# A change to a kernel

A Trainium2 kernel in raw Bass. Each change is traced through the code before it is run; then its result is given, and at the end why.

## The inputs

The reference program's inputs, by name, type and shape:

~~~text
x: float32 [3125, 256]
src: int32 [50000]
dst: int32 [50000]
edge_type_8: int32 [50000]
L0_gnn_W: float32 [8, 256, 256]
L0_gnn_W_root: float32 [256, 256]
L0_gnn_bias: float32 [256]
L0_ffn_Wr: float32 [256, 8]
L0_ffn_br: float32 [8]
L0_ffn_ln_g: float32 [8, 256]
L0_ffn_ln_b: float32 [8, 256]
L0_ffn_W1: float32 [8, 256, 1024]
L0_ffn_b1: float32 [8, 1024]
L0_ffn_W2: float32 [8, 1024, 256]
L0_ffn_b2: float32 [8, 256]
~~~

## The kernel

This version passes the check below. Parts that the changes do not touch are left out, as marked.

~~~python
from contextlib import ExitStack
import concourse.bass as bass
from concourse import mybir
P = 128
F32, F16 = mybir.dt.float32, mybir.dt.float16
I32, U32 = mybir.dt.int32, mybir.dt.uint32
ALU = mybir.AluOpType
ACT = mybir.ActivationFunctionType
AX = mybir.AxisListType
ENG = mybir.EngineType
ds = bass.ds
W_SCALE = 64.0
Y_SCALE = 16.0
INV_SCALE = 16384.0
EPS = 1e-5
# ... lines 16 to 18 left out
def wait_from_first(eng, sem, value):
    if not (isinstance(value, int) and value <= 0):
        eng.wait_ge(sem, value)
def build(nc, a, out):
    N, D = a["x"].shape
    E = a["src"].shape[0]
    R = a["L0_gnn_W"].shape[0]
    NX = a["L0_ffn_Wr"].shape[1]
    H = a["L0_ffn_W1"].shape[2]
    NT = ceil_div(N, P)
    LAST = N - (NT - 1) * P
    ET = ceil_div(E, P)
    EC = ceil_div(ET, P)
    KC = D // P
    HC = H // P
# ... lines 34 to 37 left out
    PW = max(COUNT_STEPS * NT, PAIRS + UNROLL)
    PW = ceil_div(PW, UNROLL) * UNROLL
    DUMMY = NT
    ST = (2 * N) // P + NX
# ... lines 42 to 44 left out
    xn_table = nc.dram_tensor("xn_table", (NT * P, D), F32).ap()
    with ExitStack() as whole:
        def sem(name):
            return whole.enter_context(nc.semaphore(name))
        def sb(name, shape, dt, ctx=whole):
            return ctx.enter_context(nc.sbuf_tensor(name, shape, dt))
        def ps(name, ctx, shape=(P, 512), dt=F32):
            return ctx.enter_context(nc.psum_tensor(name, list(shape), dt))
        ident = sb("ident", [P, P], F32)
# ... lines 54 to 58 left out
        br_row = sb("br_row", [P, NX], F32)
        wr = sb("wr", [P, KC, NX], F32)
        acc = sb("acc", [P, NT + 1, D], F32)
        G0, B0, B10 = 0, KC * NX, 2 * KC * NX
        rows_loaded = sem("rows_loaded")
        consts_ready, steps = sem("consts_ready"), sem("dve_steps")
        done_steps = [0]
        def link(dve, ins):
            done_steps[0] += 1
            ins.then_inc(steps, 1)
            dve.wait_ge(steps, done_steps[0])
        def inverse_of_root(dve, result, root, value):
            link(dve, nc.vector.reciprocal(result[:], root[:]))
            link(dve, nc.vector.tensor_tensor(result[:], result[:], value[:], ALU.mult))
            link(dve, nc.vector.tensor_tensor(root[:], root[:], result[:], ALU.add))
            link(dve, nc.vector.tensor_scalar(root[:], root[:], 0.5, None, ALU.mult))
            link(dve, nc.vector.reciprocal(result[:], root[:]))
        dst_rel = sb("dst_rel", [P, PW], F32)
# ... lines 77 to 82 left out
        with ExitStack() as to2:
# ... lines 84 to 89 left out
            with ExitStack() as s1:
# ... lines 91 to 106 left out
                last = sb("last", [P, EC], F32, s1)
# ... lines 108 to 120 left out
                stats = sb("stats", [P, NT, 6], F32, s1)
                mv = sb("mv", [P, NT, 2], F32, s1)
                var_eps = sb("var_eps", [P, NT], F32, s1)
                std = sb("std", [P, NT], F32, s1)
                rstd = sb("rstd", [P, NT], F32, s1)
                var_ready, root_ready = sem("var_ready"), sem("root_ready")
# ... lines 127 to 140 left out
                with nc.Block() as block:
# ... lines 142 to 179 left out
                    def _(pool):
# ... lines 181 to 194 left out
                        pool.affine_select(out=ident[:], in_=ones[:], compare_op=ALU.is_equal, fill=0.0,
                                           base=0, pattern=[[-1, P]], channel_multiplier=1).then_inc(consts_ready, 1)
                        pool.affine_select(out=ident_h[:], in_=ones[:], compare_op=ALU.is_equal, fill=0.0,
                                           base=0, pattern=[[-1, P]], channel_multiplier=1).then_inc(consts_ready, 1)
                        pool.affine_select(out=lower[:], in_=ones[:], compare_op=ALU.is_gt, fill=0.0,
                                           base=0, pattern=[[1, P]], channel_multiplier=-1).then_inc(consts_ready, 1)
                    @block.vector
                    def _(dve):
# ... lines 203 to 229 left out
                        for c in range(EC):
                            V.tensor_scalar(off_f[:, c, :], ones[:], offset[:, c:c + 1], None, ALU.mult)
                            ins = V.tensor_scalar(before_end[:, c, :], iota_pair[:], end_v[:, c:c + 1], None, ALU.is_lt)
# ... lines 233 to 237 left out
                        for t in range(NT):
                            ins = V.bn_stats(stats[:, t, :], xs[:, t, :])
                        link(dve, ins)
                        for t in range(NT):
                            ins = V.bn_aggr(mv[:, t, :], stats[:, t, :])
# ... lines 243 to 264 left out
                    def _(pe):
# ... lines 266 to 273 left out
                        for t, p in ((off_f, p_off), (dst_f, p_dst), (seg_f, p_seg), (typ_f, p_typ)):
                            for c in range(EC):
                                mm = pe.matmul(p[:, 0:PW], t[:, c, :], pair_hot[:, c, :],
                                               start=(c == 0), stop=(c == EC - 1))
                            mm.then_inc(pair_cols_ready, 1)
            with ExitStack() as s2:
# ... lines 280 to 287 left out
                p_turn = ps("p_turn", s2, (P, 1024), F16)
# ... lines 289 to 292 left out
                turned, xt_ready = sem("turned"), sem("xt_ready")
# ... lines 294 to 310 left out
                with nc.Block() as block:
                    @block.tensor
                    def _(pe):
                        def turn(t, par):
                            pe.wait_ge(lo_split, t + 1)
                            wait_from_first(pe, xt_ready, t)
                            for n in range(2 * KC):
                                part, c = divmod(n, KC)
                                mm = pe.transpose(p_turn[:, n * P:(n + 1) * P],
                                                  parts[:, par, part, c * P:(c + 1) * P], ident_h[:])
                            mm.then_inc(turned, 1)
                        def tick(t, half, par):
                            if is_tile(t + 1):
                                turn(t + 1, 1 - par)
                            pe.wait_ge(xt_ready, t + 1)
                            for q in range(NY + 1):
                                lo, hi = q * 512, min((q + 1) * 512, (R + 1) * D)
                                if q < NY:
                                    o = p_y[q][:, :]
                                    wait_from_first(pe, y_lo, NY * t + (q + 1 - NY))
                                else:
                                    o = p_root[:, 0:D]
                                    wait_from_first(pe, root_kept, t)
                                terms = [(xp, wp, c) for c in range(KC) for xp, wp in ((0, wgh), (0, wgl), (1, wgh))]
                                for n, (xp, wp, c) in enumerate(terms):
                                    mm = pe.matmul(o, xt[:, par, (xp * KC + c) * P:(xp * KC + c + 1) * P], wp[:, c, lo:hi],
                                                   start=(n == 0), stop=(n == len(terms) - 1))
                                mm.then_inc(y_made if q < NY else root_made, 1)
                            nos = nc.values_load_multi_w_load_instructions(
                                blk[0:1, ds(t * CS, CS)], engines=(ENG.PE,), min_val=0, max_val=DUMMY,
                                skip_runtime_bounds_check_because="clamped to DUMMY on chip")[1]
                            pe.wait_ge(rels_set, t + 1)
                            pe.wait_ge(hots_made, t + 1)
                            for j in range(CS):
                                mm = pe.matmul(p_cnt[:, ds(nos[j] * R, R)], hot[:, par, j, :], rel_now[:, par, j, :],
                                               start=False, stop=isinstance(t, int) and t * CS + j == NT * CS - 1)
                            mm.then_inc(counts_made, 1)
# ... lines 348 to 351 left out
                    def _(act):
# ... lines 353 to 359 left out
                        def tick(t, half, par):
                            if is_tile(t + 2):
                                split_hi(t + 2, par)
                            if is_tile(t + 1):
                                keep_turned(t + 1, 1 - par)
                            wait_from_first(act, counts_made, t - 1)
                            nc.scalar.activation(rel_now[:, par, :, :], rel_hot[:, ds(t * CS, CS), :], ACT.Copy
                                                 ).then_inc(rels_set, 1)
                            wait_from_first(act, y_stored[par], 16 * half)
                            for q in range(NY):
                                act.wait_ge(y_made, NY * t + (q + 1))
                                nc.scalar.activation(ystage[:, par, 2 * q:2 * q + 2, 0, :],
                                                     p_y[q][:, :].rearrange("p (r d) -> p r d", d=D),
                                                     ACT.Copy, scale=Y_SCALE / W_SCALE).then_inc(y_hi, 1)
# ... lines 374 to 378 left out
                    def _(sp):
                        def tick(t, half, par):
                            sp.wait_ge(y_lo, NY * t + NY)
                            row = y_rows[t, :, :] if isinstance(t, int) else \
                                y_rows[ds(t, 1), :, :].rearrange("a p d -> (a p) d")
                            sp.dma_start(row, ystage[:, par, :, :, :].rearrange("p r i d -> p (r i d)")
                                         ).then_inc(y_stored[par], 16)
                        over_tiles(sp, tick)
                        sp.wait_ge(y_stored[0], 16 * ((NT + 1) // 2))
                        sp.wait_ge(y_stored[1], 16 * (NT // 2))
                    @block.vector
                    def _(dve):
                        V = nc.vector
                        def split_lo(t, par):
                            dve.wait_ge(hi_split, t + 1)
                            wait_from_first(dve, turned, t - 1)
                            V.tensor_tensor(parts[:, par, 1, :], tile_of(xs, t), parts[:, par, 0, :],
                                            ALU.subtract).then_inc(lo_split, 1)
                        def tick(t, half, par):
                            if is_tile(t + 2):
                                split_lo(t + 2, par)
                            wait_from_first(dve, counts_made, t - 1)
                            V.tensor_tensor(hot[:, par, :, :], iota_h[:].unsqueeze(1).to_broadcast([P, CS, P]),
                                            dst_rel[:, ds(t * CS, CS)].unsqueeze(2).to_broadcast([P, CS, P]),
                                            ALU.is_equal).then_inc(hots_made, 1)
                            for q in range(NY):
                                dve.wait_ge(y_hi, NY * t + (q + 1))
                                V.scalar_tensor_tensor(ystage[:, par, 2 * q:2 * q + 2, 1, :],
                                                       p_y[q][:, :].rearrange("p (r d) -> p r d", d=D), Y_SCALE / W_SCALE,
                                                       ystage[:, par, 2 * q:2 * q + 2, 0, :],
                                                       ALU.mult, ALU.subtract).then_inc(y_lo, 1)
                            dve.wait_ge(root_made, t + 1)
                            V.scalar_tensor_tensor(tile_of(acc, t), p_root[:, 0:D], 1.0 / W_SCALE, bias_row[:],
                                                   ALU.mult, ALU.add).then_inc(root_kept, 1)
                        dve.wait_ge(rows_loaded, 48)
# ... lines 414 to 425 left out
        with ExitStack() as s3:
            U = UNROLL
            PIECE = H // 2
# ... lines 429 to 475 left out
            with nc.Block() as block:
                @block.sync
                def _(sp):
                    def unit(kind, i):
                        for piece in range(2):
                            wait_from_first(sp, w_lo, 2 * (i + kind * UNITS) + (piece - 1))
                            if kind == 0:
                                source = w1_src[ds(i, 1), :, piece * PIECE:(piece + 1) * PIECE].rearrange("a k h -> (a k) h")
                            else:
                                q = HC // 4
                                source = w2_src[ds(i, 1), :, piece * q:(piece + 1) * q, :].rearrange("a k q d -> (a k) q d")
                            sp.dma_start(staged(kind, piece), source).then_inc(w_loaded[piece], 16)
# ... lines 488 to 493 left out
                def _(pool):
                    def tick(g, half, par, kind, i):
                        if is_group(g):
                            pool.wait_ge(idx_set, g + 1)
                            for j in range(U):
                                if j % 2 == 0:
                                    wait_from_first(pool, summed, g * U + (j + 2 - 2 * U))
                                    pool.sem_inc(gather_clear)
                                pool.indirect_dma_start(
                                    out=gathered[:, par, j, :, :].rearrange("p i d -> p (i d)"), out_offset=None,
                                    in_=y_table[:, :], in_offset=bass.IndirectOffsetOnAxis(ap=idx_now[:, par, j:j + 1], axis=0),
                                ).then_inc(rows_in[par], 16)
                    over_groups(pool, tick)
                @block.scalar
                def _(act):
                    def set_idx(g, half, par):
                        if is_group(g):
                            wait_from_first(act, rows_in[par], 16 * U * half)
                            nc.scalar.activation(idx_now[:, par, :], row_idx[:, ds(g * U, U)], ACT.Copy).then_inc(idx_set, 1)
# ... lines 513 to 517 left out
                    def hot_hi(g, par):
                        if is_group(g):
                            act.wait_ge(weighed, g + 1)
                            wait_from_first(act, summed, g * U - U)
                            for j in range(U):
                                ins = nc.scalar.activation(hot_w[:, par, 0, j, :], hot[:, par, j, :], ACT.Copy,
                                                           scale=weight[:, par, j, 0:1])
                            ins.then_inc(hots_hi, 1)
                    def w_hi_part(kind, i, piece):
                        if kind is not None:
                            act.wait_ge(w_loaded[piece], 16 * (i + kind * UNITS) + 16)
                            nc.scalar.activation(w_part(kind, i, piece, 0), staged(kind, piece),
                                                 ACT.Copy, scale=W_SCALE).then_inc(w_hi, 1)
                    def tick(g, half, par, kind, i):
                        if not isinstance(g, int) or g >= 2:
                            set_idx(g, half, par)
                        w_hi_part(kind, i, 0)
                        hot_hi(g - 1, 1 - par)
                        keep_turned(g, par)
                        w_hi_part(kind, i, 1)
# ... lines 538 to 541 left out
                def _(pe):
                    def turn(g, par):
                        if is_group(g):
                            pe.wait_ge(hots3, 4 * g + 4)
                            wait_from_first(pe, hots_kept, g - 1)
                            for j in range(U):
                                mm = pe.transpose(p_hot[par][:, j * P:(j + 1) * P], hot[:, par, j, :], ident_h[:])
                            mm.then_inc(hots_turned, 1)
                    def lookup(g, par):
                        if is_group(g):
# ... lines 552 to 554 left out
                            for j in range(U):
                                mm = pe.matmul(p_inv[par][:, j * 2 * R:(j + 1) * 2 * R], hot_t[:, par, j * P:(j + 1) * P],
                                               inv_parts[:, ds(nos[j], 1), :, :].rearrange("p a i r -> p (a i r)"),
                                               start=True, stop=True)
                            mm.then_inc(inv_found, 1)
                    def sum_pairs(g, half, par, js):
                        if is_group(g):
# ... lines 562 to 565 left out
                            for j in js:
                                wait_from_first(pe, added, g * U + (j - 3))
                                for n, (hp, yp) in enumerate(((0, 0), (0, 1), (1, 0))):
                                    mm = pe.matmul(p_sum[j % 4][:, 0:D], hot_w[:, par, hp, j, :], gathered[:, par, j, yp, :],
                                                   start=(n == 0), stop=(n == 2))
                                mm.then_inc(summed, 1)
                    def tick(g, half, par, kind, i):
                        sum_pairs(g - 2, half - 1, par, range(0, U // 2))
                        turn(g, par)
                        sum_pairs(g - 2, half - 1, par, range(U // 2, U))
                        lookup(g, par)
                    over_groups(pe, tick)
                @block.vector
                def _(dve):
                    V = nc.vector
                    def add(g, j, nos):
                        if is_group(g):
                            dve.wait_ge(summed, g * U + (j + 1))
                            wait_from_first(dve, added, g * U + j)
                            here = acc[:, ds(nos[j], 1), :].rearrange("p a d -> p (a d)")
                            V.scalar_tensor_tensor(here, p_sum[j % 4][:, 0:D], 1.0 / (Y_SCALE * INV_SCALE), here,
                                                   ALU.mult, ALU.add).then_inc(added, 1)
                    QUARTER = U // 4
                    def one_hots(g, par, quarter):
                        if is_group(g):
# ... lines 591 to 594 left out
                            V.tensor_tensor(hot[:, par, at, :], iota_h[:].unsqueeze(1).to_broadcast([P, QUARTER, P]),
                                            dst_rel[:, ds(g * U + at.start, QUARTER)].unsqueeze(2).to_broadcast([P, QUARTER, P]),
                                            ALU.is_equal).then_inc(hots3, 1)
                    def pick(g, par):
                        if is_group(g):
                            dve.wait_ge(inv_found, g + 1)
                            wait_from_first(dve, weighed, g)
                            V.tensor_tensor(picked[:], p_inv[par][:, 0:U * 2 * R].rearrange("p (u i r) -> p u i r", u=U, r=R),
                                            rel_hot[:, ds(g * U, U), :].unsqueeze(2).to_broadcast([P, U, 2, R]),
                                            ALU.mult).then_inc(picks_made, 1)
# ... lines 605 to 608 left out
                    def hot_lo(g, par, quarter):
                        if is_group(g):
# ... lines 611 to 614 left out
                            V.tensor_tensor(hot_w[:, par, 1, at, :], hot[:, par, at, :],
                                            weight[:, par, at, 1].unsqueeze(2).to_broadcast([P, QUARTER, P]),
                                            ALU.mult).then_inc(hots_lo, 1)
                    def w_lo_part(kind, i, piece):
                        if kind is not None:
                            dve.wait_ge(w_hi, 2 * (i + kind * UNITS) + (piece + 1))
                            V.scalar_tensor_tensor(w_part(kind, i, piece, 1), staged(kind, piece), W_SCALE,
                                                   w_part(kind, i, piece, 0), ALU.mult, ALU.subtract).then_inc(w_lo, 1)
                    def tick(g, half, par, kind, i):
                        nos = blocks(g - 2, ENG.DVE) if is_group(g - 2) else None
                        one_hots(g, par, 0)
                        add(g - 2, 0, nos)
                        pick(g - 1, 1 - par)
                        one_hots(g, par, 1)
                        add(g - 2, 1, nos)
                        weigh(g - 1, 1 - par)
                        one_hots(g, par, 2)
                        add(g - 2, 2, nos)
                        one_hots(g, par, 3)
                        for j in range(3, 7):
                            add(g - 2, j, nos)
                            hot_lo(g - 1, 1 - par, j - 3)
                            if j == 4:
                                w_lo_part(kind, i, 0)
                        add(g - 2, 7, nos)
                        w_lo_part(kind, i, 1)
                    over_groups(dve, tick)
        logits = sb("logits", [P, NT, NX], F32)
        slot_read = sb("slot_read", [P, ST], F32)
        slot_add = sb("slot_add", [P, ST], F32)
        slot_w = sb("slot_w", [P, ST], F32)
        tile_expert = sb("tile_expert", [P, ST], I32)
        b2_rows = sb("b2_rows", [P, NX, D], F32)
        b2_loaded = sem("b2_loaded")
        TG = 5
        NG = NT // TG
        assert NT == TG * NG and NG % 2 == 1 and NG >= 3
        def over_pairs(eng, count, tick):
            tail = 2 + count % 2
            tick(0, 0, 0)
            tick(1, 0, 1)
            if count - tail > 2:
                with eng.Fori(0, (count - tail - 2) // 2) as i:
                    tick(2 * i + 2, i + 1, 0)
                    tick(2 * i + 3, i + 1, 1)
            for i in range(max(2, count - tail), count):
                tick(i, i // 2, i % 2)
# ... lines 662 to 756 stand in the diff
                                wait_from_first(act, tile_logit, TG * g)
# ... lines 758 to 776 stand in the diff
                            if t + 1 < TG:
# ... lines 778 to 788 stand in the diff
            iota_e, iota_slot = arr("iota_e", [NX]), arr("iota_slot", [ST])
            hot_k = [arr(f"hot_k{k}", [NT, NX]) for k in range(2)]
            top = [arr(f"top{k}", [NT]) for k in range(2)]
            lower_than, cand, rest = (arr(n, [NT, NX]) for n in ("lower_than", "cand", "rest"))
            which, gap, ratio, one_more = (arr(n, [NT]) for n in ("which", "gap", "ratio", "one_more"))
            wk = arr("wk", [2, NT])
            valid, far, tok1 = (arr(n, [NT]) for n in ("valid", "far", "tok1"))
            chosen, both, scan0, scan1, place = (arr(n, [NT, NX]) for n in ("chosen", "both", "scan0", "scan1", "place"))
            fill, tiles_f, begin_e, end_e, base_e = (arr(n, [NX]) for n in ("fill", "tiles_f", "begin_e", "end_e", "base_e"))
            fill_i, tiles_i = arr("fill_i", [NX], I32), arr("tiles_i", [NX], I32)
            where = [arr(f"where{k}", [NT]) for k in range(2)]
            where_i, tile_i = arr("where_i", [2, NT], I32), arr("tile_i", [2, NT], I32)
            slot_tile, slot_row = arr("slot_tile", [2, NT]), arr("slot_row", [2, NT])
            ended, expert_f = arr("ended", [ST, NX]), arr("expert_f", [ST])
            row_hot, tile_vals = arr("row_hot", [2, P]), arr("tile_vals", [2, 2, ST])
            trash, unused = arr("trash", [1]), arr("unused", [ST])
            p_rank, p_tot, p_slot = ps("p_rank", s4b), ps("p_tot", s4b), ps("p_slot", s4b)
            iotas_ready, gap_ready, ratio_ready = sem("iotas_ready"), sem("gap_ready"), sem("ratio_ready")
            chosen_ready, ranks_ready = sem("chosen_ready"), sem("ranks_ready")
            vals_ready, vals_used = sem("vals_ready"), sem("vals_used")
            with nc.Block() as block:
                @block.gpsimd
                def _(pool):
                    imp = dict(allow_small_or_imprecise_dtypes=True)
                    pool.iota(iota_e[:], [[1, NX]], base=0, channel_multiplier=0, **imp).then_inc(iotas_ready, 1)
                    pool.iota(iota_slot[:], [[1, ST]], base=0, channel_multiplier=0, **imp).then_inc(iotas_ready, 1)
                    pool.iota(trash[:], [[0, 1]], base=N + 1, channel_multiplier=1, **imp).then_inc(iotas_ready, 1)
                @block.scalar
                def _(act):
                    act.wait_ge(gap_ready, 1)
                    nc.scalar.activation(ratio[:], gap[:], ACT.Exp).then_inc(ratio_ready, 1)
                @block.tensor
                def _(pe):
                    pe.wait_ge(chosen_ready, 1)
                    flat = chosen[:].rearrange("p t e -> p (t e)")
                    pe.matmul(p_rank[:, 0:NT * NX], lower[:], flat, start=True, stop=True)
                    pe.matmul(p_tot[:, 0:NT * NX], ones[:], flat, start=True, stop=True).then_inc(ranks_ready, 1)
                    def add_tile(t):
                        for k in range(2):
                            pe.wait_ge(vals_ready, 2 * t + (k + 1))
                            pe.matmul(p_slot[:, 0:2 * ST], row_hot[:, k, :], tile_vals[:, k, :, :].rearrange("p a s -> p (a s)"),
                                      start=(isinstance(t, int) and t + k == 0),
                                      stop=(isinstance(t, int) and t + k == NT)).then_inc(vals_used, 1)
# ... lines 832 to 836 left out
                def _(dve):
                    V = nc.vector
                    grid = [P, NT, NX]
                    def per_tile(ap):
                        return ap.unsqueeze(2).to_broadcast(grid)
                    def per_expert(ap):
                        return ap.unsqueeze(1).to_broadcast(grid)
                    dve.wait_ge(iotas_ready, 3)
                    for k, source in enumerate((logits, rest)):
                        link(dve, V.tensor_reduce(top[k][:], source[:], AX.X, ALU.max))
                        link(dve, V.tensor_tensor(lower_than[:], source[:], per_tile(top[k][:]), ALU.is_lt))
                        link(dve, V.scalar_tensor_tensor(cand[:], lower_than[:], 99.0, per_expert(iota_e[:]), ALU.mult, ALU.add))
                        link(dve, V.tensor_reduce(which[:], cand[:], AX.X, ALU.min))
                        link(dve, V.tensor_tensor(hot_k[k][:], per_expert(iota_e[:]), per_tile(which[:]), ALU.is_equal))
                        if k == 0:
                            link(dve, V.scalar_tensor_tensor(rest[:], hot_k[0][:], -1.0e30, logits[:], ALU.mult, ALU.add))
                    V.tensor_tensor(gap[:], top[1][:], top[0][:], ALU.subtract).then_inc(gap_ready, 1)
                    V.tensor_scalar(valid[:], iota_col[:], float(N), None, ALU.is_lt)
                    V.tensor_scalar(far[:], iota_col[:], float(N), FAR, ALU.is_ge, ALU.mult)
                    V.tensor_scalar(tok1[:], iota_col[:], 1.0, None, ALU.add)
                    link(dve, V.tensor_tensor(both[:], hot_k[0][:], hot_k[1][:], ALU.add))
                    V.tensor_tensor(chosen[:], both[:], per_tile(valid[:]), ALU.mult).then_inc(chosen_ready, 1)
                    dve.wait_ge(ratio_ready, 1)
                    link(dve, V.tensor_scalar(one_more[:], ratio[:], 1.0, None, ALU.add))
                    link(dve, V.reciprocal(wk[:, 0, :], one_more[:]))
                    link(dve, V.tensor_tensor(wk[:, 1, :], wk[:, 0, :], ratio[:], ALU.mult))
                    dve.wait_ge(ranks_ready, 1)
                    link(dve, V.tensor_copy(scan0[:], p_tot[:, 0:NT * NX].rearrange("p (t e) -> p t e", e=NX)))
                    old, new, shift = scan0, scan1, 1
                    while shift < NT:
                        V.tensor_copy(new[:, 0:shift, :], old[:, 0:shift, :])
                        link(dve, V.tensor_tensor(new[:, shift:, :], old[:, shift:, :], old[:, 0:NT - shift, :], ALU.add))
                        old, new, shift = new, old, 2 * shift
# ... lines 870 to 874 left out
                    for e in range(1, NX):
                        link(dve, V.tensor_tensor(begin_e[:, e:e + 1], begin_e[:, e - 1:e], tiles_f[:, e - 1:e], ALU.add))
                    V.tensor_scalar(base_e[:], begin_e[:], float(P), None, ALU.mult)
                    link(dve, V.tensor_tensor(end_e[:], begin_e[:], tiles_f[:], ALU.add))
                    link(dve, V.tensor_tensor(ended[:], end_e[:].unsqueeze(1).to_broadcast([P, ST, NX]),
                                              iota_slot[:].unsqueeze(2).to_broadcast([P, ST, NX]), ALU.is_le))
                    link(dve, V.tensor_reduce(expert_f[:], ended[:], AX.X, ALU.add))
                    link(dve, V.tensor_scalar(expert_f[:], expert_f[:], float(NX - 1), None, ALU.min))
# ... lines 883 to 894 left out
                    def tile_tick(t):
                        for k in range(2):
# ... lines 897 to 900 left out
                            V.tensor_scalar(tile_vals[:, k, 1, :], iota_slot[:], slot_tile[:, k, ds(t, 1)], wk[:, k, ds(t, 1)],
                                            ALU.is_equal, ALU.mult).then_inc(vals_ready, 1)
# ... lines 903 to 910 left out
        with ExitStack() as s5:
            HALF = HC // 2
# ... lines 913 to 930 left out
            turned, xe_made, xe_hi, xe_ready = sem("turned5"), sem("xe_made"), sem("xe_hi"), sem("xe_ready")
# ... lines 932 to 955 left out
            with nc.Block() as block:
                @block.gpsimd
                def _(pool):
                    def gather(s, half, par):
                        if exists(s):
                            pool.wait_ge(read_set, s + 1)
                            wait_from_first(pool, turned, s - 1)
                            pool.sem_inc(issue_clear)
# ... lines 964 to 967 left out
                    def add_out(s, half, par):
                        if exists(s):
# ... lines 970 to 973 left out
                            pool.sem_inc(issue_clear)
# ... lines 975 to 978 left out
                    def tick(s, half, par):
                        gather(s + 2, half + 1, par)
                        add_out(s - 2, half - 1, par)
# ... lines 982 to 989 left out
                def _(act):
                    def set_read(s, half, par):
                        if exists(s):
                            wait_from_first(act, rows_in[par], 16 * half)
                            nc.scalar.activation(read_now[:, par:par + 1], slot_read[:, ds(s, 1)], ACT.Copy).then_inc(read_set, 1)
                    def set_add(s, half, par):
                        if exists(s):
                            wait_from_first(act, y_added[par], 16 * half)
                            nc.scalar.activation(add_now[:, par:par + 1], slot_add[:, ds(s, 1)], ACT.Copy).then_inc(add_set, 1)
# ... lines 999 to 1002 left out
                    def tick(s, half, par, expert):
                        set_read(s + 2, half + 1, par)
                        set_add(s - 2, half - 1, par)
                        for k in range(2):
                            if k == 1:
                                x_hi(s + 1, 1 - par)
                            act.wait_ge(hidden_made, 2 * s + (k + 1))
                            wait_from_first(act, h_ready, 2 * s - (1 - k))
                            for q in range(HALF):
                                ins = nc.scalar.activation(
                                    h32[:, k, q * P:(q + 1) * P], p_h[k][:, q * P:(q + 1) * P], ACT.Gelu,
                                    bias=params[:, ds(expert * HC + (B10 + k * HALF + q), 1)], scale=1.0 / W_SCALE)
                            ins.then_inc(gelu_done, 1)
# ... lines 1016 to 1022 left out
                def _(pe):
                    def turn(s, half, par):
                        if exists(s):
                            pe.wait_ge(rows_in[par], 16 * half + 16)
                            wait_from_first(pe, xe_made, KC * s)
                            for c in range(KC):
                                mm = pe.transpose(p_x[:, c * P:(c + 1) * P], rows[:, par, c * P:(c + 1) * P], ident[:])
                            mm.then_inc(turned, 1)
                    def up(s, par, expert, hc):
# ... lines 1032 to 1034 left out
                        for c in range(KC):
                            at = ds(expert * (KC * H) + (c * H + hc * P), P)
                            for n, (wp, xp) in enumerate(((w1h_f, xe_h), (w1h_f, xe_l), (w1l_f, xe_h))):
                                mm = pe.matmul(p_h[k][:, q * P:(q + 1) * P], wp[:, at], xp[:, par, c, :],
                                               start=(c + n == 0), stop=(c == KC - 1 and n == 2))
                        if q == HALF - 1:
                            mm.then_inc(hidden_made, 1)
                    def down(s, par, expert, hc):
# ... lines 1043 to 1049 left out
                        mm = pe.matmul(p_y[par][:, 0:D], h_l[:, par, hc * P:(hc + 1) * P], w2_f[:, ds(at, D)],
                                       start=False, stop=(hc == HC - 1))
                        if hc == HC - 1:
                            mm.then_inc(y_made, 1)
                    def tick(s, half, par, before, expert):
                        pe.wait_ge(xe_ready, s + 1)
                        for hc in range(HC):
                            if hc == HALF:
                                turn(s + 1, half + par, 1 - par)
                            up(s, par, expert, hc)
                            if exists(s - 1):
                                down(s - 1, 1 - par, before, hc)
                    turn(0, 0, 0)
                    over_tiles5(pe, ENG.PE, tick, -1, 2)
                    last = experts_of(ENG.PE, ST - 1, 1)
# ... lines 1065 to 1067 left out
                def _(dve):
                    V = nc.vector
                    def apply_ln(s, par, expert):
                        if exists(s):
                            dve.wait_ge(turned, s + 1)
                            wait_from_first(dve, xe_ready, s)
                            for c in range(KC):
                                V.tensor_scalar(xe[:, c, :], p_x[:, c * P:(c + 1) * P], params[:, ds(expert * KC + (G0 + c), 1)],
                                                params[:, ds(expert * KC + (B0 + c), 1)], ALU.mult, ALU.add).then_inc(xe_made, 1)
                    def x_lo(s, par):
                        if exists(s):
                            dve.wait_ge(xe_hi, s + 1)
                            V.tensor_tensor(xe_l[:, par, :, :], xe[:], xe_h[:, par, :, :], ALU.subtract).then_inc(xe_ready, 1)
                    def weigh(s, half, par, expert):
                        if exists(s):
                            dve.wait_ge(y_made, s + 1)
                            wait_from_first(dve, y_ready, s)
                            V.scalar_tensor_tensor(y_lo[:], p_y[par][:, D:2 * D], 1.0 / W_SCALE,
                                                   b2_rows[:, ds(expert, 1), :].rearrange("p a d -> p (a d)"),
                                                   ALU.mult, ALU.add).then_inc(y_lo_made, 1)
# ... lines 1088 to 1100 left out
                    def tick(s, half, par, before, expert, after):
                        apply_ln(s + 1, 1 - par, after)
                        split_hidden(s, par, 0)
                        x_lo(s + 1, 1 - par)
                        weigh(s - 1, half - 1 + par, 1 - par, before)
                        split_hidden(s, par, 1)
# ... lines 1107 to 1111 left out
                    last = experts_of(ENG.DVE, ST - 1, 1)
                    weigh(ST - 1, (ST - 1) // 2, (ST - 1) % 2, last[0])
def kernel(**inputs):
# ... lines 1115 to 1126 left out
    result = run(nc, [arrays], core_ids=[0]).results[0]["out_0"]
    return result[:n]
~~~

## The check

Each version is built for the chip and then run in the instruction-level simulator with its race detector on. The run must end, and the outputs must be finite and agree with the reference within bounds. A version can fail by a data race, a semaphore race, a deadlock, NaN or inf, wrong values, a read of memory that it has not written, or a refusal by the build. The simulator fills memory that was never written with NaN and refuses most reads of bytes that still belong to an earlier tile. The race detector takes semaphore waits and drains, with what follows from them, as order. Queue order serves between TensorE's matmuls and transposes, except in the row-tile case below; on another engine it does not order a compute instruction's write after an earlier compute instruction's read, whatever the distance. It also counts as data races, when nothing orders them, two engines on one PSUM bank and 32-partition quadrant, reads included; two matmuls from different row tiles of one tiling mode into one bank and quadrant; and two Pool instructions in which different Q7 cores both read or both write the same 16 partitions, the cores being counted from each operand's start partition. A wait on an engine's compute instruction covers its earlier compute instructions. Most reads of SBUF or PSUM bytes last written under another tensor's name are refused, padding included.

## Change 1, to the kernel above

~~~diff
--- before.py
+++ after.py
@@ -662,95 +662,107 @@
         def row_group(t, n, ap):
             return ap[ds(t * P, n * P), :].rearrange("(t p) d -> p t d", p=P)
         with ExitStack() as s4:
+            x_in = sb("x_in", [P, 2, TG, D], F32, s4)
             xr = sb("xr", [P, 2, TG, D], F32, s4)
             xn = sb("xn", [P, TG, D], F32, s4)
             xr_t = sb("xr_t", [P, 2, D], F32, s4)
             stats = sb("stats4", [P, TG, 6], F32, s4)
             mv = sb("mv4", [P, TG, 2], F32, s4)
-            var_eps, std, rstd = (sb(n, [P, TG], F32, s4) for n in ("var_eps4", "std4", "rstd4"))
+            var_eps, std, rstd = (sb(n, [P, 2, TG], F32, s4) for n in ("var_eps4", "std4", "rstd4"))
+            shift = sb("shift", [P, TG], F32, s4)
+            total, squares = sb("total", [P, TG], F32, s4), sb("squares", [P, TG], F32, s4)
+            mean2, mean2_sq, var2 = (sb(n, [P, TG], F32, s4) for n in ("mean2", "mean2_sq", "var2"))
+            squared = dst_rel[:, 0:D]
             p_turn = [ps(f"p_turn4{k}", s4) for k in range(2)]
             p_logit = [ps(f"p_logit{k}", s4) for k in range(2)]
-            xr_loaded = [sem("xr_loaded0"), sem("xr_loaded1")]
+            x_in_loaded = [sem("x_in_loaded0"), sem("x_in_loaded1")]
             x1_ready, x1_stored, xn_ready, xn_stored = sem("x1_ready"), sem("x1_stored"), sem("xn_ready"), sem("xn_stored")
-            ln_ready, var_ready, root_ready = sem("ln_ready"), sem("var_ready4"), sem("root_ready4")
+            var_ready, root_ready, shift_ready = sem("var_ready4"), sem("root_ready4"), sem("shift_ready")
+            xr_ready, squares_ready = sem("xr_ready"), sem("squares_ready")
+            squared_steps = sem("squared_steps")
             turned, kept, tile_logit, logit_kept = sem("turned4"), sem("kept4"), sem("tile_logit"), sem("logit_kept")
             with nc.Block() as block:
                 @block.sync
                 def _(sp):
-                    def load(g, half, par):
-                        if isinstance(g, int) and g == NG - 1:
-                            sp.dma_start(xr[:, par, 0:TG - 1, :], row_group(g * TG, TG - 1, x)).then_inc(xr_loaded[par], 16)
-                            sp.dma_start(xr[0:LAST, par, TG - 1, :], x[(NT - 1) * P:N, :]).then_inc(xr_loaded[par], 16)
+                    def load(g):
+                        par = g % 2
+                        if g == NG - 1:
+                            sp.dma_start(x_in[:, par, 0:TG - 1, :], row_group(g * TG, TG - 1, x)).then_inc(x_in_loaded[par], 16)
+                            sp.dma_start(x_in[0:LAST, par, TG - 1, :], x[(NT - 1) * P:N, :]).then_inc(x_in_loaded[par], 16)
                         else:
-                            sp.dma_start(xr[:, par, :, :], row_group(g * TG, TG, x)).then_inc(xr_loaded[par], 16)
-                    def tick(g, half, par):
-                        sp.wait_ge(x1_ready, g + 1)
-                        tiles = acc[:, ds(g * TG, TG), :]
-                        sp.dma_start(row_group(g * TG, TG, out), tiles).then_inc(x1_stored, 16)
-                        sp.wait_ge(xn_ready, g + 1)
-                        sp.dma_start(row_group(g * TG, TG, xn_table), xn[:]).then_inc(xn_stored, 16)
-                        if not isinstance(g, int) or g + 2 < NG:
-                            sp.wait_ge(turned, TG * g + TG)
-                            load(g + 2, half + 1, par)
-                    load(0, 0, 0)
-                    load(1, 0, 1)
+                            sp.dma_start(x_in[:, par, :, :], row_group(g * TG, TG, x)).then_inc(x_in_loaded[par], 16)
+                    load(0)
+                    load(1)
                     sp.dma_start(b2_rows[:], a["L0_ffn_b2"].partition_broadcast(P)).then_inc(b2_loaded, 16)
-                    over_pairs(sp, NG, tick)
+                    for g in range(NG + 1):
+                        if g < NG:
+                            sp.wait_ge(x1_ready, g + 1)
+                            if g + 2 < NG:
+                                load(g + 2)
+                            sp.dma_start(row_group(g * TG, TG, out), acc[:, g * TG:(g + 1) * TG, :]).then_inc(x1_stored, 16)
+                        if g > 0:
+                            sp.wait_ge(xn_ready, g)
+                            sp.dma_start(row_group((g - 1) * TG, TG, xn_table), xn[:]).then_inc(xn_stored, 16)
                     sp.dma_start(out[NT * P:N + P, :], acc[0:N + P - NT * P, NT, :]).then_inc(x1_stored, 16)
                     sp.wait_ge(x1_stored, 16 * (NG + 1))
                     sp.wait_ge(xn_stored, 16 * NG)
                 @block.vector
                 def _(dve):
                     V = nc.vector
-                    def norm(g, second, source, result):
-                        for t in range(TG):
-                            ins = V.bn_stats(stats[:, t, :], source(t))
-                        ins.then_inc(ln_steps, 1)
-                        dve.wait_ge(ln_steps, 2 * (2 * g + second) + 1)
-                        for t in range(TG):
-                            ins = V.bn_aggr(mv[:, t, :], stats[:, t, :])
-                        ins.then_inc(ln_steps, 1)
-                        dve.wait_ge(ln_steps, 2 * (2 * g + second) + 2)
-                        V.tensor_scalar(var_eps[:], mv[:, :, 1], EPS, None, ALU.add).then_inc(var_ready, 1)
-                        dve.wait_ge(root_ready, 2 * g + second + 1)
-                        base = 5 * (2 * g + second)
-                        for n, make in enumerate((
-                                lambda: V.reciprocal(rstd[:], std[:]),
-                                lambda: V.tensor_tensor(rstd[:], rstd[:], var_eps[:], ALU.mult),
-                                lambda: V.tensor_tensor(std[:], std[:], rstd[:], ALU.add),
-                                lambda: V.tensor_scalar(std[:], std[:], 0.5, None, ALU.mult),
-                                lambda: V.reciprocal(rstd[:], std[:]))):
-                            make().then_inc(newton_steps, 1)
-                            dve.wait_ge(newton_steps, base + n + 1)
-                        for t in range(TG):
-                            ins = V.tensor_scalar(result(t), source(t), mv[:, t, 0:1], rstd[:, t:t + 1], ALU.subtract, ALU.mult)
-                        return ins
-                    def tick(g, half, par):
-                        final = isinstance(g, int) and g == NG - 1
-                        dve.wait_ge(xr_loaded[par], (16 * half + 32) if final else 16 * half + 16)
-                        def node(t):
-                            return acc[:, ds(g * TG + t, 1), :].rearrange("p a d -> p (a d)")
-                        for t in range(TG):
-                            ins = V.scalar_tensor_tensor(node(t), node(t), 0.0, xr[:, par, t, :], ALU.max, ALU.add)
-                        ins.then_inc(x1_ready, 1)
-                        dve.wait_ge(x1_ready, g + 1)
-                        norm(g, 0, node, lambda t: xr[:, par, t, :]).then_inc(ln_ready, 1)
-                        dve.wait_ge(ln_ready, g + 1)
-                        wait_from_first(dve, xn_stored, 16 * g)
-                        norm(g, 1, lambda t: xr[:, par, t, :], lambda t: xn[:, t, :]).then_inc(xn_ready, 1)
-                        dve.wait_ge(tile_logit, TG * g + TG)
-                        V.tensor_tensor(logits[:, ds(g * TG, TG), :],
-                                        p_logit[par][:, 0:TG * NX].rearrange("p (t e) -> p t e", e=NX),
-                                        br_row[:].unsqueeze(1).to_broadcast([P, TG, NX]), ALU.add).then_inc(logit_kept, 1)
-                    ln_steps, newton_steps = sem("ln_steps"), sem("newton_steps")
-                    over_pairs(dve, NG, tick)
+                    link(dve, V.memset(var_eps[:, 1, :], 1.0))
+                    for g in range(NG + 1):
+                        if g < NG:
+                            nodes = acc[:, g * TG:(g + 1) * TG, :]
+                            dve.wait_ge(x_in_loaded[g % 2], 16 * (g // 2) + (32 if g == NG - 1 else 16))
+                            V.scalar_tensor_tensor(nodes, nodes, 0.0, x_in[:, g % 2, :, :], ALU.max, ALU.add).then_inc(x1_ready, 1)
+                            dve.wait_ge(x1_ready, g + 1)
+                            for t in range(TG):
+                                ins = V.bn_stats(stats[:, t, :], nodes[:, t, :])
+                            link(dve, ins)
+                            for t in range(TG):
+                                ins = V.bn_aggr(mv[:, t, :], stats[:, t, :])
+                            link(dve, ins)
+                            last = V.tensor_scalar(var_eps[:, 0, :], mv[:, :, 1], EPS, None, ALU.add)
+                        if g > 0:
+                            dve.wait_ge(squares_ready, g)
+                            wait_from_first(dve, xn_ready, g - 1)
+                            link(dve, V.tensor_scalar(mean2[:], total[:], 1.0 / D, None, ALU.mult))
+                            link(dve, V.tensor_tensor(mean2_sq[:], mean2[:], mean2[:], ALU.mult))
+                            link(dve, V.scalar_tensor_tensor(var2[:], squares[:], 1.0 / D, mean2_sq[:], ALU.mult, ALU.subtract))
+                            last = V.tensor_scalar(var_eps[:, 1, :], var2[:], EPS, None, ALU.add)
+                        last.then_inc(var_ready, 1)
+                        dve.wait_ge(root_ready, g + 1)
+                        inverse_of_root(dve, rstd, std, var_eps)
+                        if g < NG:
+                            V.scalar_tensor_tensor(shift[:], mv[:, :, 0], -1.0, rstd[:, 0, :], ALU.mult, ALU.mult).then_inc(shift_ready, 1)
+                        if g > 0:
+                            wait_from_first(dve, xn_stored, 16 * (g - 1))
+                            for t in range(TG):
+                                ins = V.tensor_scalar(xn[:, t, :], xr[:, (g - 1) % 2, t, :], mean2[:, t:t + 1],
+                                                      rstd[:, 1, t:t + 1], ALU.subtract, ALU.mult)
+                            ins.then_inc(xn_ready, 1)
+                            dve.wait_ge(tile_logit, TG * g)
+                            V.tensor_tensor(logits[:, (g - 1) * TG:g * TG, :],
+                                            p_logit[(g - 1) % 2][:, 0:TG * NX].rearrange("p (t e) -> p t e", e=NX),
+                                            br_row[:].unsqueeze(1).to_broadcast([P, TG, NX]), ALU.add).then_inc(logit_kept, 1)
                 @block.scalar
                 def _(act):
-                    def tick(g, half, par):
-                        act.wait_ge(var_ready, 2 * g + 1)
+                    for g in range(NG + 1):
+                        act.wait_ge(var_ready, g + 1)
                         nc.scalar.activation(std[:], var_eps[:], ACT.Sqrt).then_inc(root_ready, 1)
-                        act.wait_ge(var_ready, 2 * g + 2)
-                        nc.scalar.activation(std[:], var_eps[:], ACT.Sqrt).then_inc(root_ready, 1)
+                        if g == NG:
+                            break
+                        act.wait_ge(shift_ready, g + 1)
+                        for t in range(TG):
+                            nc.scalar.activation(xr[:, g % 2, t, :], acc[:, g * TG + t, :], ACT.Identity, bias=shift[:, t:t + 1],
+                                                 scale=rstd[:, 0, t:t + 1], accum_out=total[:, t:t + 1]).then_inc(xr_ready, 1)
+                        for t in range(TG):
+                            act.wait_ge(xr_ready, TG * g + (t + 1))
+                            wait_from_first(act, squared_steps, TG * g + t)
+                            nc.scalar.activation(squared, xr[:, g % 2, t, :], ACT.Square,
+                                                 accum_out=squares[:, t:t + 1]).then_inc(squared_steps, 1)
+                        act.wait_ge(squared_steps, TG * g + TG)
+                        act.sem_inc(squares_ready)
                         for t in range(TG):
                             act.wait_ge(turned, TG * g + (t + 1))
                             if t < 2:
@@ -758,19 +770,19 @@
                             else:
                                 act.wait_ge(tile_logit, TG * g + (t - 1))
                             nc.scalar.activation(xr_t[:, t % 2, :], p_turn[t % 2][:, 0:D], ACT.Copy).then_inc(kept, 1)
-                    over_pairs(act, NG, tick)
                 @block.tensor
                 def _(pe):
-                    def tick(g, half, par):
+                    pe.wait_ge(rows_loaded, 48)
+                    for g in range(NG):
                         def turn(t):
+                            pe.wait_ge(xr_ready, TG * g + (t + 1))
                             if t < 2:
                                 wait_from_first(pe, kept, TG * g)
                             else:
                                 pe.wait_ge(kept, TG * g + (t - 1))
                             for c in range(KC):
-                                mm = pe.transpose(p_turn[t % 2][:, c * P:(c + 1) * P], xr[:, par, t, c * P:(c + 1) * P], ident[:])
+                                mm = pe.transpose(p_turn[t % 2][:, c * P:(c + 1) * P], xr[:, g % 2, t, c * P:(c + 1) * P], ident[:])
                             mm.then_inc(turned, 1)
-                        pe.wait_ge(ln_ready, g + 1)
                         wait_from_first(pe, logit_kept, g - 1)
                         turn(0)
                         for t in range(TG):
@@ -778,11 +790,9 @@
                                 turn(t + 1)
                             pe.wait_ge(kept, TG * g + (t + 1))
                             for c in range(KC):
-                                mm = pe.matmul(p_logit[par][:, t * NX:(t + 1) * NX], xr_t[:, t % 2, c * P:(c + 1) * P],
+                                mm = pe.matmul(p_logit[g % 2][:, t * NX:(t + 1) * NX], xr_t[:, t % 2, c * P:(c + 1) * P],
                                                wr[:, c, :], start=(c == 0), stop=(c == KC - 1))
                             mm.then_inc(tile_logit, 1)
-                    pe.wait_ge(rows_loaded, 48)
-                    over_pairs(pe, NG, tick)
         with ExitStack() as s4b:
             def arr(name, shape, dt=F32):
                 return sb(name, [P] + list(shape), dt, s4b)
~~~

### Trace

1. The hunks in order.
 - Allocations: new `x_in` [P,2,TG,D]. `var_eps`, `std` and `rstd` grow to [P,2,TG]. `shift`, `total`, `squares`, `mean2`, `mean2_sq` and `var2` are new. `squared` is an alias of `dst_rel[:, 0:D]`. Semaphores `x_in_loaded`, `shift_ready`, `xr_ready`, `squares_ready` and `squared_steps` replace `xr_loaded` and `ln_ready`.
 - SP: static loop of NG+1 trips; loads go to `x_in`, and the store of `xn` trails by one group.
 - DVE: group g's first norm and group g-1's second norm share one root of [P,2,TG].
 - ACT: Identity with `accum_out` makes `xr`; Square with `accum_out` makes the squares.
 - PE: each `turn` waits on `xr_ready`; `p_logit[par]` becomes `p_logit[g % 2]`.

2. Loads of `x_in`. Slot g%2 is read by the x1 instruction, which increments `x1_ready`; SP issues `load(g + 2)` after `wait_ge(x1_ready, g + 1)`. With NG=3: g=0 waits for 16 on semaphore 0, g=1 for 16 on semaphore 1, and g=2 for 16*1+32=48 on semaphore 0, which is one full load plus two pieces. The last pair is issued only after the count of 16 was consumed, so no early completion can meet a lower wait.
 Are rows LAST..P of the last tile unwritten? NG is odd, so slot (NG-1)%2 is 0, and `load(0)` filled that slot completely under the same name. The bytes are stale but finite.

3. First use of the doubled arrays. At g=0 the Sqrt reads all of `var_eps`. Half 1 comes from `link(dve, V.memset(var_eps[:, 1, :], 1.0))` and half 0 from the `last` instruction carrying `var_ready`. ACT writes all of `std`, so Newton has both halves. At g=NG half 0 holds the previous group's value, already written. Nothing is read unwritten.

4. In a middle trip `last` is reassigned and only the half 1 instruction increments. Is half 0 ordered for ACT? It is earlier on DVE, and a wait on an engine's instruction covers earlier ones. Count: one `var_ready` per trip against `wait_ge(var_ready, g + 1)`; one `root_ready` likewise. The `link` counts rise in plain Python loops, with no `Fori` here, so they stay exact.

5. DVE rewriting what DVE read. `mv[:, :, 0]` is read by the shift instruction and `bn_aggr` rewrites it next trip. Shift is not linked; is the rewrite ordered? Trip g+1 issues x1 and then waits `x1_ready >= g+2`; x1 is later than shift in the queue, so the wait covers it. `mean2` and `rstd[:, 1]` are read by the `xn` instructions of trip g-1; trip g executes `wait_from_first(dve, xn_ready, g - 1)`, and exactly g-1 increments exist by then. At trip 1 there is no earlier reader. At g=NG, where no x1 wait exists, that same wait at NG-1 covers shift's read of `rstd[:, 0]` as well.

6. DVE against ACT. ACT reads `rstd[:, 0]` and `shift` in its trip g. DVE rewrites both in trip g+1 after `wait_ge(squares_ready, g + 1)`. ACT issues that increment through `act.sem_inc`, a sequencer instruction. The Trainium skill's PSUM page warns that a sequencer increment does not signal completion of prior engine work. Here `act.wait_ge(squared_steps, TG * g + TG)` stands directly before it, and `squared_steps` is attached to the Squares, so all five and the earlier Identities are complete. This closes.
 `total` and `squares`: DVE reads them in trip g+1 through links, then raises `shift_ready` to g+2; ACT overwrites them only after that.

7. ACT on itself. Square t waits `xr_ready >= TG*g+t+1`, which orders its read of `xr`. All Squares write the same dump; Square t waits `squared_steps >= TG*g+t`, hence the previous Square is done, with 0 at the start and 5 at g=1, t=0. Accumulator columns are distinct. The `xr` slot g%2 was last read by group g-2's Squares (waited), PE turns (ACT waited on `turned` in its trip g-2) and DVE's `xn` in trip g-1. For the last, DVE's trip g waits `xn_ready >= g-1`, then raises `shift_ready` to g+1, which ACT awaits. Closed.

8. Is `dst_rel[:, 0:D]` legal and free? It lives in `whole`, its printed readers are the s2 and s3 blocks, and none appears after. The width needs PW >= D. PW comes from COUNT_STEPS*NT and PAIRS+UNROLL, whose constants are left out, so this cannot be computed; the printed lines show no conflict.

9. PE and PSUM. The removed `ln_ready` wait is replaced by `xr_ready` per tile: group 1, tile 0 waits for 6. `p_turn[t % 2]` is reused after `kept` reaches TG*g or TG*g+t-1, unchanged. At group g PE waits `logit_kept >= g-1`; DVE produces that at trip g-1 by reading group g-2, the last user of the same bank. DVE reads `p_logit[(g - 1) % 2]` after `tile_logit >= TG*g` while PE writes the other parity: distinct tensors of one bank each. No collision.

10. Does anything cycle? DVE trip g needs `squares_ready` g from ACT trip g-1, which needs `shift_ready` g from DVE trip g-1. ACT's tail of trip g-1 needs PE group g-1, which needs `logit_kept` g-2, an older DVE trip. DVE's `tile_logit` wait at 5g needs ACT's copies of trip g-1, which come before ACT's next Sqrt. SP trip g waits `x1_ready` g+1 before `xn_ready` g, and DVE raises them in that order; `load(g)` went out in SP trip g-2. At g=NG ACT breaks after Sqrt and DVE needs only earlier results. No cycle.

11. Stores. `xn` for group g-1 is rewritten after `xn_stored >= 16*(g-1)`; at g=2 that is 16, the store of group 0. Only one such store is in flight at a time. `acc` is only read after x1.

12. Arithmetic. Identity gives x*rstd - mean*rstd, the first norm. `var2` is squares/D - mean2 squared; `xr` has mean near 0 and variance near 1, so cancellation is negligible, and EPS keeps the root positive for a flat row. The logits still come from `xr`. The operands are SBUF fp32, and the [P,1] bias and scale are forms the skill allows ACTIVATE. SBUF growth is `x_in` (two slots of TG*D fp32) plus small arrays; the total cannot be formed from the printed lines.

13. Forecast: a pass. The riskiest new access is DVE's read of `total` and `squares` behind a sequencer increment, closed by `act.wait_ge(squared_steps, TG * g + TG)`. The remaining doubts are the unprinted width of `dst_rel` and the space total.

Verdict before the run: it passes the check (chance of passing: 83 in 100).

### Result

The version passed the check.

## Why change 1 passed

A near version failed with a data race:

~~~text
RaceCondition: Single-core race (core 0)
WRITE(mean2) without proper synchronization with prior op READ(mean2) which is DVE instruction #1431, but this WRITE is only synchronized with DVE instructions through #1430.
Prior Instruction I-6259 : DVE TensorScalarPtr wait:S[xn_stored]>=48 out=[dt.float32@xn_set:[[1280, 128], [1, 256]]] in=[dt.float32@xr_set+1280:[[2560, 128], [1, 256]], dt.float32@mean2_set:[[5, 128], [1, 1]], dt.float32@rstd4_set+5:[[10, 128], [1, 1]]] op0=AluOpType.subtract reverse0=False op1=AluOpType.mult reverse1=False apply_transpose=False is_tensor_scalar_addr=False is_scalar_tensor_tensor=False is_tensor_tensor_scan=False negate_second_output=False 
[cut]
~~~

From that version to this one:

~~~diff
--- before.py
+++ after.py
@@ -726,4 +726,5 @@
                         if g > 0:
                             dve.wait_ge(squares_ready, g)
+                            wait_from_first(dve, xn_ready, g - 1)
                             link(dve, V.tensor_scalar(mean2[:], total[:], 1.0 / D, None, ALU.mult))
                             link(dve, V.tensor_tensor(mean2_sq[:], mean2[:], mean2[:], ALU.mult))
~~~

The easiest place to break is DVE's last trip, `g == NG`. There `link(dve, V.tensor_scalar(mean2[:], total[:], 1.0 / D, None, ALU.mult))` overwrites `mean2`, which the previous trip's `xn` instructions read as a scalar. In earlier trips the wait `dve.wait_ge(x1_ready, g + 1)` and the links after it already cover those reads. The last trip skips that block, and `wait_ge(squares_ready, g)` reaches back only as far as the `shift_ready` instruction, which precedes the `xn` instructions. The added `wait_from_first(dve, xn_ready, g - 1)` closes the gap.

The near version lacks exactly that line. Its message names a write of `mean2` against the read in DVE #1431, synchronized only through #1430, likely the shift instruction. The read waits for `xn_stored` at 48, so 16*(g-1) gives g = 4, and `xr_set+1280` is slot 1, tile 0. The unprotected rewrite is thus likely trip 5, which makes NG 5.

The deciding rule comes from the check's text: outside TensorE, queue order does not order a compute instruction's write after an earlier compute instruction's read. The message applies it to DVE.

On a chip. No chip run of this version is shown, and a pass in the simulator leaves that open.

The trace in hindsight. The forecast was right. Step 5 decided it: it quotes the line that the near version lacks and counts g-1 increments of `xn_ready` by trip g. It also sees that "no x1 wait exists" at g=NG, though it ties that remark to `shift` and `rstd[:, 0]` rather than to `mean2`, the case the near run exposed.

Step 2's trip with NG=3 is a hypothetical; the near message points to NG=5, where the last load wait is 16*2+32=64 on semaphore 0, with the same slot 0. Step 13 picked a different line as the riskiest.

The pass settles the open doubts of steps 8 and 12, the width of `dst_rel` and the space total, which rested on left-out lines.

To carry over. When a loop is skewed so that two groups share a trip, check the final trip on its own: waits inside the skipped `if g < NG` half may have been ordering the other half's rewrites after earlier reads on the same VectorE queue.
